# DLRM tower: order of the top-MLP ReLU and the last diagonal fill on ScalarE, with a matching TensorE wait before moment banks are reused

A Trainium2 kernel in raw Bass, reviewed for correctness before it was run.

## The reference

~~~python
import numpy as np
import jax
import jax.numpy as jnp
def _softmax(x, axis=-1):
    return jax.nn.softmax(x, axis=axis)
def _gelu(x):
    return jax.nn.gelu(x, approximate=True)
def _silu(x):
    return jax.nn.silu(x)
def _sigmoid(x):
    return jax.nn.sigmoid(x)
def _layernorm(x, axis=-1, eps=1e-05):
    m = jnp.mean(x, axis=axis, keepdims=True)
    v = jnp.var(x, axis=axis, keepdims=True)
    return (x - m) / jnp.sqrt(v + eps)
def _scatter_add(tgt, idx, src, axis=0):
    return tgt.at[idx].add(src)
def _segment_sum(src, seg, n):
    return jax.ops.segment_sum(src, seg, n)
kernel_name = 'mk_dlrm_tower_d1_rec_r8_aae74c'
def setup_inputs(seed: int=0):
    np.random.seed(seed)
    _w = jnp.asarray
    def _rec_inputs():
        import jax
        import jax.numpy as jnp
        _tk = jax.random.key(seed)
        dense_ctx = jax.random.normal(jax.random.fold_in(_tk, 190), (512, 16), jnp.float32)
        ids = jnp.stack([jax.random.randint(jax.random.fold_in(_tk, 200 + f), (512,), 0, v, jnp.int32) for f, v in enumerate([12500, 12500, 1000, 125000, 12500, 125000, 1000, 1000, 12500, 1000, 1250, 12500, 125000, 125000, 1250, 125000, 1000, 12500, 1250, 125000, 12500, 1250, 125000, 1250, 1250, 1250])], axis=1)
        tbl_0 = 0.05 * jax.random.normal(jax.random.fold_in(_tk, 500 + 0), (12500, 32), jnp.float32)
        tbl_1 = 0.05 * jax.random.normal(jax.random.fold_in(_tk, 500 + 1), (12500, 32), jnp.float32)
        tbl_2 = 0.05 * jax.random.normal(jax.random.fold_in(_tk, 500 + 2), (1000, 32), jnp.float32)
        tbl_3 = 0.05 * jax.random.normal(jax.random.fold_in(_tk, 500 + 3), (125000, 32), jnp.float32)
        tbl_4 = 0.05 * jax.random.normal(jax.random.fold_in(_tk, 500 + 4), (12500, 32), jnp.float32)
        tbl_5 = 0.05 * jax.random.normal(jax.random.fold_in(_tk, 500 + 5), (125000, 32), jnp.float32)
        tbl_6 = 0.05 * jax.random.normal(jax.random.fold_in(_tk, 500 + 6), (1000, 32), jnp.float32)
        tbl_7 = 0.05 * jax.random.normal(jax.random.fold_in(_tk, 500 + 7), (1000, 32), jnp.float32)
        tbl_8 = 0.05 * jax.random.normal(jax.random.fold_in(_tk, 500 + 8), (12500, 32), jnp.float32)
        tbl_9 = 0.05 * jax.random.normal(jax.random.fold_in(_tk, 500 + 9), (1000, 32), jnp.float32)
        tbl_10 = 0.05 * jax.random.normal(jax.random.fold_in(_tk, 500 + 10), (1250, 32), jnp.float32)
        tbl_11 = 0.05 * jax.random.normal(jax.random.fold_in(_tk, 500 + 11), (12500, 32), jnp.float32)
        tbl_12 = 0.05 * jax.random.normal(jax.random.fold_in(_tk, 500 + 12), (125000, 32), jnp.float32)
        tbl_13 = 0.05 * jax.random.normal(jax.random.fold_in(_tk, 500 + 13), (125000, 32), jnp.float32)
        tbl_14 = 0.05 * jax.random.normal(jax.random.fold_in(_tk, 500 + 14), (1250, 32), jnp.float32)
        tbl_15 = 0.05 * jax.random.normal(jax.random.fold_in(_tk, 500 + 15), (125000, 32), jnp.float32)
        tbl_16 = 0.05 * jax.random.normal(jax.random.fold_in(_tk, 500 + 16), (1000, 32), jnp.float32)
        tbl_17 = 0.05 * jax.random.normal(jax.random.fold_in(_tk, 500 + 17), (12500, 32), jnp.float32)
        tbl_18 = 0.05 * jax.random.normal(jax.random.fold_in(_tk, 500 + 18), (1250, 32), jnp.float32)
        tbl_19 = 0.05 * jax.random.normal(jax.random.fold_in(_tk, 500 + 19), (125000, 32), jnp.float32)
        tbl_20 = 0.05 * jax.random.normal(jax.random.fold_in(_tk, 500 + 20), (12500, 32), jnp.float32)
        tbl_21 = 0.05 * jax.random.normal(jax.random.fold_in(_tk, 500 + 21), (1250, 32), jnp.float32)
        tbl_22 = 0.05 * jax.random.normal(jax.random.fold_in(_tk, 500 + 22), (125000, 32), jnp.float32)
        tbl_23 = 0.05 * jax.random.normal(jax.random.fold_in(_tk, 500 + 23), (1250, 32), jnp.float32)
        tbl_24 = 0.05 * jax.random.normal(jax.random.fold_in(_tk, 500 + 24), (1250, 32), jnp.float32)
        tbl_25 = 0.05 * jax.random.normal(jax.random.fold_in(_tk, 500 + 25), (1250, 32), jnp.float32)
        _rk = jax.random.fold_in(_tk, 7)
        W_top1 = 0.0606339 * jax.random.normal(jax.random.fold_in(_tk, 801), (272, 512), jnp.float32)
        W_top2 = 0.0441942 * jax.random.normal(jax.random.fold_in(_tk, 802), (512, 256), jnp.float32)
        W_top3 = 0.0625 * jax.random.normal(jax.random.fold_in(_tk, 803), (256, 1), jnp.float32)
        b_top1 = jnp.zeros((512,), jnp.float32)
        b_top2 = jnp.zeros((256,), jnp.float32)
        return (dense_ctx, ids, tbl_0, tbl_1, tbl_2, tbl_3, tbl_4, tbl_5, tbl_6, tbl_7, tbl_8, tbl_9, tbl_10, tbl_11, tbl_12, tbl_13, tbl_14, tbl_15, tbl_16, tbl_17, tbl_18, tbl_19, tbl_20, tbl_21, tbl_22, tbl_23, tbl_24, tbl_25, W_top1, b_top1, W_top2, b_top2, W_top3)
    dense_ctx, ids, tbl_0, tbl_1, tbl_2, tbl_3, tbl_4, tbl_5, tbl_6, tbl_7, tbl_8, tbl_9, tbl_10, tbl_11, tbl_12, tbl_13, tbl_14, tbl_15, tbl_16, tbl_17, tbl_18, tbl_19, tbl_20, tbl_21, tbl_22, tbl_23, tbl_24, tbl_25, W_top1, b_top1, W_top2, b_top2, W_top3 = _rec_inputs()
    def _L0_rec_setup():
        import jax, jax.numpy as jnp
        import numpy as np
        M_FIELDS = 26
        H1 = 128
        H2 = 128
        BATCH = 256
        EMB_K = 32
        def _cin_layer(x_prev, x0, W, b):
            return jnp.einsum('bik,bjk,hij->bhk', x_prev, x0, W) + b[None, :, None]
        key = jax.random.key(seed)
        k0, k1, k2, k3, k4 = jax.random.split(key, 5)
        inputs = jax.random.normal(k0, (BATCH, M_FIELDS, EMB_K), dtype=jnp.float32)
        W1 = jax.random.normal(k1, (H1, M_FIELDS, M_FIELDS), dtype=jnp.float32) * 0.05
        b1 = jax.random.normal(k2, (H1,), dtype=jnp.float32) * 0.05
        W2 = jax.random.normal(k3, (H2, H1, M_FIELDS), dtype=jnp.float32) * 0.05
        b2 = jax.random.normal(k4, (H2,), dtype=jnp.float32) * 0.05
        return {'inputs': inputs, 'W1': W1, 'b1': b1, 'W2': W2, 'b2': b2}
    _L0_rec_all = _L0_rec_setup()
    _L0_rec_in = {k: v for k, v in _L0_rec_all.items() if k in ('W1', 'b1', 'W2', 'b2')}
    del _L0_rec_all
    return {'dense_ctx': dense_ctx, 'ids': ids, 'tbl_0': tbl_0, 'tbl_1': tbl_1, 'tbl_2': tbl_2, 'tbl_3': tbl_3, 'tbl_4': tbl_4, 'tbl_5': tbl_5, 'tbl_6': tbl_6, 'tbl_7': tbl_7, 'tbl_8': tbl_8, 'tbl_9': tbl_9, 'tbl_10': tbl_10, 'tbl_11': tbl_11, 'tbl_12': tbl_12, 'tbl_13': tbl_13, 'tbl_14': tbl_14, 'tbl_15': tbl_15, 'tbl_16': tbl_16, 'tbl_17': tbl_17, 'tbl_18': tbl_18, 'tbl_19': tbl_19, 'tbl_20': tbl_20, 'tbl_21': tbl_21, 'tbl_22': tbl_22, 'tbl_23': tbl_23, 'tbl_24': tbl_24, 'tbl_25': tbl_25, 'W_top1': W_top1, 'b_top1': b_top1, 'W_top2': W_top2, 'b_top2': b_top2, 'W_top3': W_top3, 'L0_rec_W1': _L0_rec_in['W1'], 'L0_rec_b1': _L0_rec_in['b1'], 'L0_rec_W2': _L0_rec_in['W2'], 'L0_rec_b2': _L0_rec_in['b2']}
def reference(dense_ctx, ids, tbl_0, tbl_1, tbl_2, tbl_3, tbl_4, tbl_5, tbl_6, tbl_7, tbl_8, tbl_9, tbl_10, tbl_11, tbl_12, tbl_13, tbl_14, tbl_15, tbl_16, tbl_17, tbl_18, tbl_19, tbl_20, tbl_21, tbl_22, tbl_23, tbl_24, tbl_25, W_top1, b_top1, W_top2, b_top2, W_top3, L0_rec_W1, L0_rec_b1, L0_rec_W2, L0_rec_b2):
    import jax
    import jax.numpy as jnp
    def _L0_rec_ref(inputs, W1, b1, W2, b2):
        import jax, jax.numpy as jnp
        import numpy as np
        M_FIELDS = 26
        H1 = 128
        H2 = 128
        BATCH = 256
        EMB_K = 32
        def _cin_layer(x_prev, x0, W, b):
            return jnp.einsum('bik,bjk,hij->bhk', x_prev, x0, W) + b[None, :, None]
        x1 = _cin_layer(inputs, inputs, W1, b1)
        x2 = _cin_layer(x1, inputs, W2, b2)
        res = jnp.concatenate([x1, x2], axis=1)
        return jnp.sum(res, axis=-1)
    e = jnp.stack([tbl_0[ids[:, 0]], tbl_1[ids[:, 1]], tbl_2[ids[:, 2]], tbl_3[ids[:, 3]], tbl_4[ids[:, 4]], tbl_5[ids[:, 5]], tbl_6[ids[:, 6]], tbl_7[ids[:, 7]], tbl_8[ids[:, 8]], tbl_9[ids[:, 9]], tbl_10[ids[:, 10]], tbl_11[ids[:, 11]], tbl_12[ids[:, 12]], tbl_13[ids[:, 13]], tbl_14[ids[:, 14]], tbl_15[ids[:, 15]], tbl_16[ids[:, 16]], tbl_17[ids[:, 17]], tbl_18[ids[:, 18]], tbl_19[ids[:, 19]], tbl_20[ids[:, 20]], tbl_21[ids[:, 21]], tbl_22[ids[:, 22]], tbl_23[ids[:, 23]], tbl_24[ids[:, 24]], tbl_25[ids[:, 25]]], axis=1)
    z = _L0_rec_ref(e, L0_rec_W1, L0_rec_b1, L0_rec_W2, L0_rec_b2)
    z = z.reshape(z.shape[0], -1)
    h = jnp.concatenate([z, dense_ctx], axis=1)
    h = jnp.maximum(h @ W_top1 + b_top1, 0.0)
    h = jnp.maximum(h @ W_top2 + b_top2, 0.0)
    y = h @ W_top3
    return y
_drawn_inputs = setup_inputs
def setup_inputs(seed=0):
    import zlib
    import numpy as np
    out = dict(_drawn_inputs(seed))
    spreads = {'b_top1': (0.0, 2.0), 'b_top2': (0.0, 0.8)}
    factors = {'tbl_0': 8.0,
     'tbl_1': 8.0,
     'tbl_2': 8.0,
     'tbl_3': 8.0,
     'tbl_4': 8.0,
     'tbl_5': 8.0,
     'tbl_6': 8.0,
     'tbl_7': 8.0,
     'tbl_8': 8.0,
     'tbl_9': 8.0,
     'tbl_10': 8.0,
     'tbl_11': 8.0,
     'tbl_12': 8.0,
     'tbl_13': 8.0,
     'tbl_14': 8.0,
     'tbl_15': 8.0,
     'tbl_16': 8.0,
     'tbl_17': 8.0,
     'tbl_18': 8.0,
     'tbl_19': 8.0,
     'tbl_20': 8.0,
     'tbl_21': 7.922,
     'tbl_22': 8.0,
     'tbl_23': 8.0,
     'tbl_24': 8.0,
     'tbl_25': 8.0,
     'L0_rec_W1': 8.0,
     'L0_rec_W2': 4.005,
     'dense_ctx': 5.365}
    for name, (base, spread) in spreads.items():
        noise = np.random.default_rng([zlib.crc32(name.encode()), seed]).standard_normal(out[name].shape)
        drawn = base * np.exp(spread * noise) if base else spread * noise
        out[name] = jnp.asarray(drawn.astype(out[name].dtype))
    for name, factor in factors.items():
        out[name] = (out[name] * factor).astype(out[name].dtype)
    return out
~~~

## The kernel before

This version passed the check below.

~~~python
from contextlib import ExitStack
import concourse.bass as bass
from concourse import mybir
F32 = mybir.dt.float32
I32 = mybir.dt.int32
ALU = mybir.AluOpType
ACT = mybir.ActivationFunctionType
P = 128
EMB = 32
FIELDS = 26
HALF = FIELDS // 2
SHIFTS = HALF // 2 + 1
WRAP = SHIFTS - 1
HPAIR = HALF * SHIFTS
PAIRS = 2 * HPAIR + 1
C1 = PAIRS - P
C, D = (0, 5), (5, 6)
JLOW = 11
def inside(group, first):
    f0, size = group
    rows = []
    for d in range(size):
        rows.append((first, f0, d, size - d))
        first += size - d
    return rows
PC = inside(C, HPAIR)
PD = inside(D, PC[-1][0] + 1)
PONE = PD[-1][0] + 1
PCD = PONE + 1
PE_ = [PCD + C[1] * D[1], PCD + C[1] * D[1] + JLOW + 1]
assert PONE == P - 1 and PE_[1] + HALF == PAIRS
ONE = FIELDS
JW = FIELDS + 1
J1 = JW - JLOW
H = 128
BATCH = 512
TILES = BATCH // P
QUADS = 4
GROUPS = P // QUADS
GSTEP = 4
STEPS = GROUPS // GSTEP
NSTEP = GSTEP * QUADS
COL_A = P + 64
COL_B = COL_A + HALF
PCOLS = COL_B + HALF + WRAP
M1 = 64 + HALF
GRAM = J1 // 2
GSLOTS = 4
BANDS = [(64, 0, 4, 0), (96, 4, 4, 0), (0, 8, 3, 1), (32, 11, 2, 1)]
K1 = 96 + HALF
PARTS = [(0, 13, COL_A), (13, 23, COL_B), (23, 26, COL_B + 10)]
WARM = 24
D_CTX = 16
N_TOP1 = 512
N_TOP2 = 256
MT1 = N_TOP1 // P
MT2 = N_TOP2 // P
def dlrm_tower(nc, dense_ctx, ids, tables, W_top1, b_top1, W_top2, b_top2, W_top3, W1, b1, W2, b2, out):
    with ExitStack() as ctx:
        def sb(name, shape, dt=F32):
            return ctx.enter_context(nc.sbuf_tensor(name, shape, dt))
        def sem(name):
            return ctx.enter_context(nc.semaphore(name))
        w1 = sb("w1", [P, FIELDS, FIELDS])
        w2 = sb("w2", [P, H, FIELDS])
        wt1 = sb("wt1", [P, 2, N_TOP1])
        wt1c = sb("wt1c", [D_CTX, N_TOP1])
        wt2 = sb("wt2", [P, MT1, N_TOP2])
        vec = sb("vec", [10, P])
        dctx = sb("dctx", [P, TILES, D_CTX])
        ident = sb("ident", [P, P])
        ones = sb("ones", [P, P])
        vecT = sb("vecT", [P, 10])
        b2x32 = sb("b2x32", [P, 1])
        dctxT = sb("dctxT", [D_CTX, BATCH])
        w2t = sb("w2t", [P, FIELDS, H])
        w1ab = sb("w1ab", [P, HALF, HALF])
        w1s = sb("w1s", [P, PAIRS])
        ct = [sb(f"ct{s}", [P, HALF, HALF, HALF]) for s in range(2)]
        folded = sb("folded", [P, FIELDS, PAIRS])
        v0 = sb("v0", [P, FIELDS, H])
        v1 = sb("v1", [P, GRAM, H])
        w1sT0 = sb("w1sT0", [P, H])
        w1c = sb("w1c", [P, GSLOTS, H])
        idx = [sb(f"idx{i}", [P, FIELDS], I32) for i in range(2)]
        rows = sb("rows", [P, FIELDS, EMB])
        prod = sb("prod", [P, GROUPS, PCOLS])
        diag = sb("diag", [P, GROUPS, JW, QUADS])
        t0 = sb("t0", [P, JW, P])
        t1 = sb("t1", [P, GRAM + GSLOTS, P])
        z = [sb(f"z{i}", [P, P]) for i in range(2)]
        h1 = sb("h1", [P, MT1, P])
        h2 = sb("h2", [P, MT2, P])
        y = sb("y", [1, BATCH])
        bank = [ctx.enter_context(nc.psum_tensor(f"bank{i}", [P, 512], F32)) for i in range(8)]
        MOM = [(bank[0], bank[1]), (bank[2], bank[3])]
        Z1, Z2 = bank[4], bank[5]
        L1 = [bank[6], bank[7], bank[2], bank[3]]
        L2, L2_LAST = bank[6:8], bank[4:6]
        L3 = bank[6]
        s_w1, s_w2, s_vec, s_ctx, s_wt = (sem(n) for n in ("s_w1", "s_w2", "s_vec", "s_ctx", "s_wt"))
        s_idx = [sem(f"s_idx{i}") for i in range(2)]
        s_got = [sem(f"s_got{i}") for i in range(3)]
        s_ident = sem("s_ident")
        s_pad = sem("s_pad")
        s_dv = sem("s_dv")
        s_w1s = sem("s_w1s")
        s_cross = sem("s_cross")
        s_su = sem("s_su")
        s_sf = sem("s_sf")
        s_turn = [sem(f"s_turn{i}") for i in range(3)]
        s_dup = sem("s_dup")
        s_diag = sem("s_diag")
        s_pa = sem("s_pa")
        s_pb = sem("s_pb")
        s_mom = sem("s_mom")
        s_e1 = sem("s_e1")
        s_e0 = sem("s_e0")
        s_eg = sem("s_eg")
        s_z = sem("s_z")
        s_zs = sem("s_zs")
        s_l1 = sem("s_l1")
        s_h1 = sem("s_h1")
        s_l2 = sem("s_l2")
        s_h2 = sem("s_h2")
        s_l3 = sem("s_l3")
        s_y = sem("s_y")
        s_out = sem("s_out")
        s_go = sem("s_go")
        setup = [("vec", 0, 1)]
        setup += [("w2t", j, min(4, FIELDS - j)) for j in range(0, FIELDS, 4)]
        setup += [("fold", j, 2) for j in range(0, FIELDS, 2)]
        setup += [("ctA", x, min(3, HALF - x)) for x in range(0, HALF, 3)]
        setup += [("ctB", x, min(3, HALF - x)) for x in range(0, HALF, 3)]
        setup += [("ctx", 0, TILES)]
        setup += [("wabT", b, n) for _, b, n, _ in BANDS]
        setup += [("w1sT", 0, 2)]
        setup += [("v0", j, min(4, FIELDS - j)) for j in range(HALF, FIELDS, 4)]
        before = len(setup)
        setup += [("v1", x, min(4, J1 - 1 - x)) for x in range(0, J1 - 1, 4)]
        setup += [("v0", j, min(4, HALF - j)) for j in range(0, HALF, 4)]
        where = {}
        for q, (kind, first, n) in enumerate(setup):
            where[kind, first] = q + 1
        done = {kind: where[kind, first] for kind, first, n in setup}
        ring = where["w1sT", 0]
        setup_bank = [q % 6 for q in range(ring)] + [4, 5, 6, 7] + [6 + q % 2 for q in range(len(setup) - before)]
        assert len(setup_bank) == len(setup)
        def freed(q):
            return max([p + 1 for p in range(q) if setup_bank[p] == setup_bank[q]], default=0)
        block = ctx.enter_context(nc.Block())
        @block.sync
        def _(sp):
            ids_v = ids.rearrange("(t p) f -> t p f", p=P)
            for i in range(2):
                sp.dma_start(idx[i][:], ids_v[i]).then_inc(s_idx[i], 16)
            sp.dma_start(w1[:], W1).then_inc(s_w1, 16)
            sp.dma_start(w2[:, 0:H // 2, :], W2[:, 0:H // 2, :]).then_inc(s_w2, 16)
            sp.dma_start(wt1[:], W_top1[0:2 * H, :].rearrange("(c p) n -> p c n", p=P)).then_inc(s_wt, 16)
            sp.dma_start(wt1c[:], W_top1[2 * H:2 * H + D_CTX, :]).then_inc(s_wt, 16)
            sp.dma_start(wt2[:], W_top2.rearrange("(c p) n -> p c n", p=P)).then_inc(s_wt, 16)
            for i in range(2):
                for part, (f0, f1, _) in enumerate(PARTS):
                    sp.wait_ge(s_got[part], 16 * (f1 - f0) * (i + 1))
                sp.dma_start(idx[i][:], ids_v[2 + i]).then_inc(s_idx[i], 16)
            sp.wait_ge(s_y, 1 + TILES)
            sp.dma_start(out.rearrange("(o b) c -> o (b c)", o=1), y[:]).then_inc(s_out, 16)
            sp.wait_ge(s_out, 16)
        @block.gpsimd
        def _(pool):
            nc.gpsimd.memset(ones[:], 1.0).then_inc(s_ident, 1)
            pool.wait_ge(s_ident, 1)
            nc.gpsimd.affine_select(out=ident[:], in_=ones[:], compare_op=ALU.is_equal, fill=0.0, base=0,
                                    pattern=[[-1, P]], channel_multiplier=1).then_inc(s_ident, 1)
            with nc.gpsimd.Fori(0, TILES // 2) as u:
                for i in range(2):
                    pool.wait_ge(s_idx[i], u * 16 + 16)
                    for part, (f0, f1, _) in enumerate(PARTS):
                        pool.wait_ge(s_turn[part], u * 2 + i + 1)
                        pool.sem_inc(s_go, 1)
                        for f in range(f0, f1):
                            pool.indirect_dma_start(
                                rows[:, f, :], None, tables[f],
                                bass.IndirectOffsetOnAxis(ap=idx[i][:, f:f + 1], axis=0)).then_inc(s_got[part], 16)
        @block.tensor
        def _(pe):
            pe.sem_inc(s_mom, STEPS)
            pe.sem_inc(s_z, 2)
            pe.sem_inc(s_y, 1)
            pe.wait_ge(s_ident, 2)
            for _ in range(WARM):
                nc.tensor.matmul(bank[7][:, 0:P], ident[:], ident[:], start=True, stop=True)
            def make(q):
                kind, x0, n = setup[q]
                ps = bank[setup_bank[q]]
                if freed(q):
                    pe.wait_ge(s_sf, freed(q))
                if kind == "vec":
                    pe.wait_ge(s_vec, 80)
                    mm = nc.tensor.transpose(ps[:, 0:10], vec[:], ident[0:10, 0:10])
                elif kind == "ctx":
                    pe.wait_ge(s_ctx, 16)
                    for i in range(n):
                        mm = nc.tensor.transpose(ps[0:D_CTX, i * P:(i + 1) * P], dctx[:, i, :], ident[:])
                elif kind == "w2t":
                    if x0 == 0:
                        pe.wait_ge(s_w2, 32)
                    for i in range(n):
                        mm = nc.tensor.transpose(ps[:, i * H:(i + 1) * H], w2[:, :, x0 + i], ident[:])
                elif kind == "fold":
                    if x0 == 0:
                        pe.wait_ge(s_w1s, 2)
                        pe.wait_ge(s_sf, done["w2t"])
                    for i in range(n):
                        mm = nc.tensor.matmul(ps[:, i * PAIRS:(i + 1) * PAIRS], w2t[:, x0 + i, :], w1s[:],
                                              start=True, stop=True)
                elif kind in ("ctA", "ctB"):
                    lo = 0 if kind == "ctA" else HALF
                    rhs = w1ab[:] if kind == "ctA" else w1ab[:].rearrange("h b a -> h a b")
                    for i in range(n):
                        mm = nc.tensor.matmul(ps[:, i * HALF * HALF:(i + 1) * HALF * HALF], w2t[:, lo + x0 + i, :], rhs,
                                              start=True, stop=True)
                elif kind == "wabT":
                    for i in range(n):
                        mm = nc.tensor.transpose(ps[0:HALF, i * H:(i + 1) * H], w1ab[:, x0 + i, :], ident[:])
                elif kind == "w1sT":
                    nc.tensor.transpose(ps[:, 0:H], w1s[:, 0:P], ident[:])
                    mm = nc.tensor.transpose(ps[0:C1, H:2 * H], w1s[:, P:PAIRS], ident[:])
                elif kind == "v0":
                    if x0 in (0, HALF):
                        pe.wait_ge(s_cross, 2 if x0 else 3)
                    for i in range(n):
                        mm = nc.tensor.transpose(ps[:, i * H:(i + 1) * H], folded[:, x0 + i, 0:P], ident[:])
                elif kind == "v1":
                    for i in range(n):
                        mm = nc.tensor.transpose(ps[0:C1, i * H:(i + 1) * H], folded[:, JLOW + x0 + i, P:PAIRS], ident[:])
                mm.then_inc(s_su, 1)
            def moments(t):
                pe.wait_ge(s_diag, t * 12 + 12)
                pe.wait_ge(s_pa, t + 1)
                for s in range(STEPS):
                    m0, m1 = MOM[s % 2]
                    pe.wait_ge(s_pb, t * STEPS + s + 1)
                    if s >= 2:
                        pe.wait_ge(s_e0, t * STEPS + s - 1)
                        pe.wait_ge(s_eg, t * STEPS + s - 1)
                    for g in range(GSTEP):
                        G = s * GSTEP + g
                        mov = diag[:, G, :, :].rearrange("p j r -> p (j r)")
                        nc.tensor.matmul(m0[:, g * P:g * P + JW * QUADS], prod[:, G, 0:P], mov, start=True, stop=True)
                        mm = nc.tensor.matmul(m1[0:M1, g * J1 * QUADS:(g + 1) * J1 * QUADS], prod[:, G, P:P + M1],
                                              mov[:, JLOW * QUADS:], start=True, stop=True)
                    mm.then_inc(s_mom, 1)
            def z2_b(t):
                pe.wait_ge(s_e0, t * STEPS + STEPS)
                for j in range(HALF, FIELDS):
                    nc.tensor.matmul(Z2[:, 0:P], v0[:, j, :], t0[:, j, :], start=j == HALF, stop=False)
            def z2_second_chunk():
                for x in range(GRAM):
                    k = slice(0, C1 if x == GRAM - 1 else 64 + C1)
                    nc.tensor.matmul(Z2[:, 0:P], v1[k, x, :], t1[k, x, :], start=False, stop=False)
            def z1(t):
                nc.tensor.matmul(Z1[:, 0:P], w1sT0[:], t0[:, ONE, :], start=True, stop=False)
                pe.wait_ge(s_eg, t * STEPS + STEPS)
                for x in range(GSLOTS):
                    mm = nc.tensor.matmul(Z1[:, 0:P], w1c[0:K1, x, :], t1[0:K1, GRAM + x, :], start=False,
                                          stop=x == GSLOTS - 1)
                mm.then_inc(s_z, 1)
            def z2_a():
                for j in range(HALF):
                    mm = nc.tensor.matmul(Z2[:, 0:P], v0[:, j, :], t0[:, j, :], start=False, stop=j == HALF - 1)
                mm.then_inc(s_z, 1)
            def chunk(m):
                return slice(m * P, (m + 1) * P)
            def mlp1(t):
                pe.wait_ge(s_y, t + 1)
                for m in range(MT1):
                    nc.tensor.matmul(L1[m][:, 0:P], wt1c[:, chunk(m)], dctxT[:, bass.ds(t * P, P)], start=True, stop=False)
                for c in range(2):
                    pe.wait_ge(s_zs, t * 2 + c + 1)
                    for m in range(MT1):
                        mm = nc.tensor.matmul(L1[m][:, 0:P], wt1[:, c, chunk(m)], z[c][:], start=False, stop=c == 1)
                        if c == 1:
                            mm.then_inc(s_l1, 1)
            def mlp2(t, banks):
                for c in range(MT1):
                    pe.wait_ge(s_h1, t * MT1 + c + 1)
                    for m in range(MT2):
                        mm = nc.tensor.matmul(banks[m][:, 0:P], wt2[:, c, chunk(m)], h1[:, c, :], start=c == 0,
                                              stop=c == MT1 - 1)
                        if c == MT1 - 1:
                            mm.then_inc(s_l2, 1)
            def mlp3(t):
                for c in range(MT2):
                    pe.wait_ge(s_h2, t * MT2 + c + 1)
                    mm = nc.tensor.matmul(L3[0:1, 0:P], vecT[:, 8 + c:9 + c], h2[:, c, :], start=c == 0, stop=c == MT2 - 1)
                mm.then_inc(s_l3, 1)
            for q in range(before):
                make(q)
            pe.wait_ge(s_sf, ring)
            pe.wait_ge(s_pad, 1)
            moments(0)
            for q in range(before, done["v1"]):
                make(q)
            z2_b(0)
            z1(0)
            for q in range(done["v1"], len(setup)):
                make(q)
            z2_second_chunk()
            pe.wait_ge(s_sf, len(setup))
            z2_a()
            pe.wait_ge(s_wt, 48)
            mlp1(0)
            with nc.tensor.Fori(1, TILES) as t:
                moments(t)
                mlp2(t - 1, L2)
                z2_b(t)
                z1(t)
                mlp3(t - 1)
                z2_second_chunk()
                z2_a()
                mlp1(t)
            mlp2(TILES - 1, L2_LAST)
            mlp3(TILES - 1)
        @block.scalar
        def _(act):
            act.dma_start(w2[:, H // 2:H, :], W2[:, H // 2:H, :]).then_inc(s_w2, 16)
            act.dma_start(vec[0:1, :], b1.rearrange("(o n) -> o n", o=1)).then_inc(s_vec, 16)
            act.dma_start(vec[1:2, :], b2.rearrange("(o n) -> o n", o=1)).then_inc(s_vec, 16)
            act.dma_start(vec[2:6, :], b_top1.rearrange("(o n) -> o n", n=P)).then_inc(s_vec, 16)
            act.dma_start(vec[6:8, :], b_top2.rearrange("(o n) -> o n", n=P)).then_inc(s_vec, 16)
            act.dma_start(vec[8:10, :], W_top3.rearrange("(o n) c -> o (n c)", n=P)).then_inc(s_vec, 16)
            act.dma_start(dctx[:], dense_ctx.rearrange("(t p) c -> p t c", p=P)).then_inc(s_ctx, 16)
            def take(q):
                kind, x0, n = setup[q]
                ps = bank[setup_bank[q]]
                act.wait_ge(s_su, q + 1)
                if kind == "vec":
                    ins = nc.scalar.copy(vecT[:], ps[:, 0:10])
                elif kind == "ctx":
                    ins = nc.scalar.copy(dctxT[:].rearrange("c (t g r) -> c t r g", t=TILES, r=QUADS),
                                         ps[0:D_CTX, 0:BATCH].rearrange("c (t r g) -> c t r g", t=TILES, r=QUADS))
                elif kind == "w2t":
                    ins = nc.scalar.copy(w2t[:, x0:x0 + n, :], ps[:, 0:n * H].rearrange("p (j h) -> p j h", h=H))
                elif kind == "fold":
                    ins = nc.scalar.copy(folded[:, x0:x0 + n, :],
                                         ps[:, 0:n * PAIRS].rearrange("p (j q) -> p j q", q=PAIRS))
                elif kind in ("ctA", "ctB"):
                    ins = nc.scalar.copy(ct[kind == "ctB"][:, x0:x0 + n, :, :].rearrange("p x b a -> p (x b a)"),
                                         ps[:, 0:n * HALF * HALF])
                elif kind == "wabT":
                    if x0 == 0:
                        act.wait_ge(s_pad, 1)
                    band, slot = next((band, slot) for band, b, _, slot in BANDS if b == x0)
                    ins = nc.scalar.copy(w1c[band:band + HALF, slot:slot + n, :],
                                         ps[0:HALF, 0:n * H].rearrange("p (j h) -> p j h", h=H))
                elif kind == "w1sT":
                    nc.scalar.copy(w1sT0[:], ps[:, 0:H])
                    ins = nc.scalar.copy(w1c[0:C1, 0, :], ps[0:C1, H:2 * H])
                elif kind == "v0":
                    ins = nc.scalar.copy(v0[:, x0:x0 + n, :], ps[:, 0:n * H].rearrange("p (j h) -> p j h", h=H))
                elif kind == "v1":
                    if x0 == 0:
                        act.wait_ge(s_pad, 1)
                    src = ps[0:C1, 0:n * H].rearrange("p (j h) -> p j h", h=H)
                    slot = x0 // 2
                    nc.scalar.copy(v1[0:C1, slot:slot + (n + 1) // 2, :], src[:, 0:n:2, :])
                    ins = nc.scalar.copy(v1[64:64 + C1, slot:slot + n // 2, :], src[:, 1:n:2, :])
                ins.then_inc(s_sf, 1)
            def fill_diag(t, parts):
                act.wait_ge(s_mom, t * STEPS + STEPS)
                for part in parts:
                    f0, f1, col = PARTS[part]
                    act.wait_ge(s_turn[part], t + 2)
                    for r in range(QUADS):
                        q = slice(32 * r, 32 * r + 32)
                        nc.scalar.copy(diag[q, :, f0:f1, r], prod[q, :, col:col + f1 - f0]).then_inc(s_diag, 1)
            def copy_moments(t):
                for s in range(STEPS):
                    m0, m1 = MOM[s % 2]
                    n = slice(s * NSTEP, (s + 1) * NSTEP)
                    act.wait_ge(s_mom, t * STEPS + STEPS + s + 1)
                    if s == 0:
                        act.wait_ge(s_z, t * 2 + 2)
                    def view(m, p, js, width):
                        return m[0:p, 0:GSTEP * width].rearrange("p (g j r) -> p j g r", g=GSTEP, r=QUADS)[:, js]
                    def dst(x, p0, p, js):
                        return x[p0:p0 + p, js, n].rearrange("p j (g r) -> p j g r", r=QUADS)
                    w = J1 * QUADS
                    nc.scalar.copy(dst(t1, 0, C1, slice(0, GRAM)), view(m1, C1, slice(0, J1, 2), w))
                    nc.scalar.copy(dst(t1, 64, C1, slice(0, GRAM - 1)), view(m1, C1, slice(1, J1 - 1, 2), w))
                    nc.scalar.copy(dst(t1, 0, C1, slice(GRAM, GRAM + 1)),
                                   view(m1, C1, slice(J1 - 1, J1), w)).then_inc(s_e1, 1)
                    nc.scalar.copy(dst(t0, 0, P, slice(0, JW)), view(m0, P, slice(0, JW), P)).then_inc(s_e0, 1)
            def copy_z1(t):
                act.wait_ge(s_z, t * 2 + 3)
                nc.scalar.copy(z[0][:], Z1[:, 0:P]).then_inc(s_zs, 1)
            def copy_z2(t):
                act.wait_ge(s_z, t * 2 + 4)
                nc.scalar.activation(z[1][:], Z2[:, 0:P], ACT.Identity, bias=b2x32[:, 0:1]).then_inc(s_zs, 1)
            def relu1(t):
                for m in range(MT1):
                    act.wait_ge(s_l1, t * MT1 + m + 1)
                    nc.scalar.activation(h1[:, m, :], L1[m][:, 0:P], ACT.Relu, bias=vecT[:, 2 + m:3 + m]).then_inc(s_h1, 1)
            def relu2(t, banks):
                for m in range(MT2):
                    act.wait_ge(s_l2, t * MT2 + m + 1)
                    nc.scalar.activation(h2[:, m, :], banks[m][:, 0:P], ACT.Relu,
                                         bias=vecT[:, 6 + m:7 + m]).then_inc(s_h2, 1)
            def copy_y(t):
                act.wait_ge(s_l3, t + 1)
                nc.scalar.copy(y[0:1, bass.ds(t * P, P)].rearrange("p (r g) -> p r g", r=QUADS),
                               L3[0:1, 0:P].rearrange("p (g r) -> p r g", r=QUADS)).then_inc(s_y, 1)
            for q in range(done["fold"]):
                take(q)
            act.wait_ge(s_pad, 1)
            fill_diag(0, [0])
            for q in range(done["fold"], ring):
                take(q)
            fill_diag(0, [1, 2])
            for q in range(ring, before):
                take(q)
            copy_moments(0)
            for q in range(before, len(setup)):
                take(q)
            fill_diag(1, [0])
            copy_z1(0)
            fill_diag(1, [1])
            copy_z2(0)
            relu1(0)
            fill_diag(1, [2])
            with nc.scalar.Fori(1, TILES - 1) as t:
                copy_moments(t)
                relu2(t - 1, L2)
                copy_y(t - 1)
                fill_diag(t + 1, [0])
                copy_z1(t)
                fill_diag(t + 1, [1])
                copy_z2(t)
                relu1(t)
                fill_diag(t + 1, [2])
            copy_moments(TILES - 1)
            relu2(TILES - 2, L2)
            copy_y(TILES - 2)
            copy_z1(TILES - 1)
            copy_z2(TILES - 1)
            relu1(TILES - 1)
            relu2(TILES - 1, L2_LAST)
            copy_y(TILES - 1)
        @block.vector
        def _(dve):
            chain = [0]
            def link(ins):
                chain[0] += 1
                ins.then_inc(s_dv, 1)
            def linked():
                dve.wait_ge(s_dv, chain[0])
            for part in range(3):
                dve.sem_inc(s_turn[part], 1)
            dve.wait_ge(s_w1, 16)
            nc.vector.tensor_tensor(w1ab[:], w1[:, 0:HALF, HALF:FIELDS].rearrange("h a b -> h b a"),
                                    w1[:, HALF:FIELDS, 0:HALF], ALU.add).then_inc(s_w1s, 1)
            w1f = w1[:].rearrange("h i l -> h (i l)")
            step = FIELDS + 1
            def diagonal(i, l, n):
                a = i * FIELDS + l
                return w1f[:, a:a + (n - 1) * step + 1:step]
            for d in range(SHIFTS):
                c, k, o = d * HALF, HALF - d, HALF
                if d == 0:
                    nc.vector.tensor_copy(w1s[:, c:c + HALF], diagonal(o, o, HALF))
                    continue
                nc.vector.tensor_tensor(w1s[:, c:c + k], diagonal(o, o + d, k), diagonal(o + d, o, k), ALU.add)
                nc.vector.tensor_tensor(w1s[:, c + k:c + HALF], diagonal(o + k, o, d), diagonal(o, o + k, d), ALU.add)
            for c, o, d, n in PC + PD:
                if d == 0:
                    nc.vector.tensor_copy(w1s[:, c:c + n], diagonal(o, o, n))
                else:
                    nc.vector.tensor_tensor(w1s[:, c:c + n], diagonal(o, o + d, n), diagonal(o + d, o, n), ALU.add)
            nc.vector.tensor_tensor(w1s[:, PCD:PE_[0]].rearrange("h (c d) -> h c d", d=D[1]), w1[:, 0:D[0], D[0]:JLOW],
                                    w1[:, D[0]:JLOW, 0:D[0]].rearrange("h d c -> h c d"), ALU.add)
            for x, c in zip((JLOW, JLOW + 1), PE_):
                nc.vector.tensor_tensor(w1s[:, c:c + x], w1[:, x, 0:x], w1[:, 0:x, x], ALU.add)
                nc.vector.tensor_copy(w1s[:, c + x:c + x + 1], w1[:, x, x:x + 1])
            dve.wait_ge(s_sf, where["vec", 0])
            nc.vector.tensor_scalar(b2x32[:], vecT[:, 1:2], float(EMB), None, ALU.mult)
            nc.vector.tensor_copy(w1s[:, PONE:PONE + 1], vecT[:, 0:1]).then_inc(s_w1s, 1)
            link(nc.vector.memset(w1c[:], 0.0))
            link(nc.vector.memset(v1[32:64, :, :], 0.0))
            link(nc.vector.memset(prod[:, :, PAIRS:COL_A], 0.0))
            link(nc.vector.memset(prod[:, :, PONE], 1.0))
            link(nc.vector.memset(diag[:], 0.0))
            link(nc.vector.memset(t1[:, GRAM:GRAM + GSLOTS, :], 0.0))
            link(nc.vector.memset(t1[32:64, 0:GRAM, :], 0.0))
            linked()
            for r in range(QUADS):
                ins = nc.vector.memset(diag[32 * r:32 * r + 32, :, ONE, r], 1.0)
            ins.then_inc(s_pad, 1)
            def fields_in(t, part):
                f0, f1, col = PARTS[part]
                dve.wait_ge(s_got[part], (t + 1) * (16 * (f1 - f0)))
                nc.vector.transpose(prod[:, :, col:col + f1 - f0].rearrange("p g f -> p f g"),
                                    rows[:, f0:f1, :]).then_inc(s_turn[part], 1)
            def half_a(t):
                dve.wait_ge(s_mom, t * STEPS + STEPS)
                fields_in(t, 0)
                dve.wait_ge(s_turn[0], t + 2)
                products_a(nc.vector, prod).then_inc(s_pa, 1)
            def half_b(t):
                fields_in(t, 1)
                dve.wait_ge(s_turn[1], t + 2)
                nc.vector.tensor_copy(prod[:, :, COL_B + HALF:COL_B + HALF + WRAP],
                                      prod[:, :, COL_B:COL_B + WRAP]).then_inc(s_dup, 1)
                fields_in(t, 2)
            def steps(t, between=()):
                dve.wait_ge(s_turn[2], t + 2)
                dve.wait_ge(s_dup, t + 1)
                for s in range(STEPS + 2):
                    if s < STEPS:
                        products_b(nc.vector, prod, s * GSTEP, GSTEP).then_inc(s_pb, 1)
                    if between and 2 <= s < STEPS:
                        add(*between[s - 2])
                    if s >= 2:
                        m1 = MOM[s % 2][1]
                        dve.wait_ge(s_mom, t * STEPS + STEPS + s - 1)
                        dve.wait_ge(s_e1, t * STEPS + s - 1)
                        if s == 2:
                            dve.wait_ge(s_z, t * 2 + 2)
                        n = slice((s - 2) * NSTEP, (s - 1) * NSTEP)
                        for p0, b, nb, slot in BANDS:
                            ins = nc.vector.tensor_copy(
                                t1[p0:p0 + HALF, GRAM + slot:GRAM + slot + nb, n].rearrange("p j (g r) -> p j g r", r=QUADS),
                                m1[64:64 + HALF, 0:GSTEP * J1 * QUADS].rearrange(
                                    "p (g j r) -> p j g r", g=GSTEP, r=QUADS)[:, HALF - JLOW + b:HALF - JLOW + b + nb])
                        ins.then_inc(s_eg, 1)
            def add(terms, second, last):
                if second:
                    linked()
                for dest, *term in terms:
                    if term[second] is not None:
                        ins = nc.vector.tensor_tensor(dest, dest, term[second], ALU.add)
                if last:
                    ins.then_inc(s_cross, 1)
                else:
                    link(ins)
            half_a(0)
            dve.wait_ge(s_sf, where["fold", HALF - 1])
            low = low_terms(folded)
            add(low, 0, False)
            add(low, 1, True)
            dve.wait_ge(s_sf, done["ctA"])
            cross = cross_a(folded, ct[0])
            add(cross, 0, False)
            add(cross, 1, True)
            half_b(0)
            cross = cross_b(folded, ct[1])
            dve.wait_ge(s_sf, done["ctB"])
            third = -(-len(cross) // 3)
            steps(0, [(cross[x * third:(x + 1) * third], second, second == 1 and x == 2)
                      for second in range(2) for x in range(3)])
            with nc.vector.Fori(1, TILES) as t:
                half_a(t)
                half_b(t)
                steps(t)
def with_dims(ap, *dims):
    return bass.AP(tensor=ap.tensor, offset=ap.offset, ap=[list(ap.ap[0])] + [list(d) for d in dims])
def weight(folded, j, pair, *dims):
    return with_dims(folded[:, j, pair:pair + 1], *[(dj * PAIRS + dp, n) for dj, dp, n in dims])
def low_terms(folded):
    terms = []
    nd = D[1]
    for col, o, d, n in PC:
        terms.append((weight(folded, D[0], col, (1, 0, nd), (0, 1, n)),
                      weight(folded, o + d, PCD + o * nd, (0, 1, nd), (1, nd, n)),
                      weight(folded, o, PCD + (o + d) * nd, (0, 1, nd), (1, nd, n)) if d else None))
    for col, o, d, n in PD:
        terms.append((weight(folded, 0, col, (1, 0, C[1]), (0, 1, n)),
                      weight(folded, o + d, PCD, (0, nd, C[1]), (1, 1, n)),
                      weight(folded, o, PCD + d, (0, nd, C[1]), (1, 1, n)) if d else None))
    e_src = (0, PE_[1] - PE_[0], 2)
    e_dst = (1, 0, 2)
    for col, o, d, n in PC + PD:
        terms.append((weight(folded, JLOW, col, e_dst, (0, 1, n)),
                      weight(folded, o + d, PE_[0] + o, e_src, (1, 1, n)),
                      weight(folded, o, PE_[0] + o + d, e_src, (1, 1, n)) if d else None))
    terms.append((weight(folded, JLOW, PCD, e_dst, (0, nd, C[1]), (0, 1, nd)),
                  weight(folded, D[0], PE_[0], e_src, (0, 1, C[1]), (1, 0, nd)),
                  weight(folded, 0, PE_[0] + D[0], e_src, (1, 0, C[1]), (0, 1, nd))))
    terms.append((weight(folded, JLOW, PE_[0], e_dst, (0, 1, JLOW)),
                  weight(folded, 0, PE_[0] + JLOW, e_src, (1, 0, JLOW)), None))
    terms.append((weight(folded, JLOW + 1, PE_[1], (0, 1, JLOW)),
                  weight(folded, 0, PE_[1] + JLOW + 1, (1, 0, JLOW)), None))
    return terms
def crossed(ct, x, a, *dims):
    return with_dims(ct[:, x, 0, a:a + 1], (HALF, HALF), *[(dx * HALF * HALF + da, n) for dx, da, n in dims])
def cross_a(folded, ct):
    def dest(col, *dims):
        return weight(folded, HALF, col, (1, 0, HALF), *dims)
    terms = []
    for col, o, d, n in PC + PD:
        terms.append((dest(col, (0, 1, n)), crossed(ct, o + d, o, (1, 1, n)),
                      crossed(ct, o, o + d, (1, 1, n)) if d else None))
    terms.append((dest(PCD, (0, D[1], C[1]), (0, 1, D[1])),
                  crossed(ct, D[0], 0, (0, 1, C[1]), (1, 0, D[1])),
                  crossed(ct, 0, D[0], (1, 0, C[1]), (0, 1, D[1]))))
    for x, col in zip((JLOW, JLOW + 1), PE_):
        terms.append((dest(col, (0, 1, x + 1)), crossed(ct, x, 0, (0, 1, x + 1)), None))
        terms.append((dest(col, (0, 1, x)), None, crossed(ct, 0, x, (1, 0, x))))
    return terms
def cross_b(folded, ct):
    terms = []
    for d in range(SHIFTS):
        for i, n, up in ((0, HALF - d, d), (HALF - d, d, d - HALF)):
            if n:
                terms.append((weight(folded, 0, d * HALF + i, (1, 0, HALF), (0, 1, n)),
                              crossed(ct, i + up, i, (1, 1, n)), crossed(ct, i, i + up, (1, 1, n)) if d else None))
    return terms
def products_a(eng, prod):
    def field(f, n=1):
        return prod[:, :, COL_A + f:COL_A + f + n]
    for col, o, d, n in PC + PD:
        eng.tensor_tensor(prod[:, :, col:col + n], field(o, n), field(o + d, n), ALU.mult)
    start = field(0)
    eng.tensor_tensor(prod[:, :, PCD:PE_[0]].rearrange("p g (c d) -> p g c d", d=D[1]),
                      with_dims(start, (PCOLS, GROUPS), (1, C[1]), (0, D[1])),
                      with_dims(field(D[0]), (PCOLS, GROUPS), (0, C[1]), (1, D[1])), ALU.mult)
    for x, col in zip((JLOW, JLOW + 1), PE_):
        ins = eng.tensor_tensor(prod[:, :, col:col + x + 1], field(0, x + 1),
                                with_dims(field(x), (PCOLS, GROUPS), (0, x + 1)), ALU.mult)
    return ins
def products_b(eng, prod, g0, groups):
    dst = prod[:, g0:g0 + groups, 0:HPAIR].rearrange("p g (d i) -> p g d i", i=HALF)
    start = prod[:, g0:g0 + groups, COL_B:COL_B + HALF]
    left = with_dims(start, (PCOLS, groups), (0, SHIFTS), (1, HALF))
    right = with_dims(start, (PCOLS, groups), (1, SHIFTS), (1, HALF))
    return eng.tensor_tensor(dst, left, right, ALU.mult)
NAMES = (["dense_ctx", "ids"] + [f"tbl_{i}" for i in range(FIELDS)]
         + ["W_top1", "b_top1", "W_top2", "b_top2", "W_top3", "L0_rec_W1", "L0_rec_b1", "L0_rec_W2", "L0_rec_b2"])
def kernel(**inputs):
    import numpy as _np
    import concourse.bacc as _bacc
    from concourse import mybir as _mybir
    from concourse.bass_utils import run_bass_kernel_spmd as _run
    nc = _bacc.Bacc("TRN2", target_bir_lowering=False, num_devices=1)
    arrays, aps = {}, {}
    for name in NAMES:
        a = _np.ascontiguousarray(inputs[name])
        arrays[f"in_{name}_dram"] = a
        aps[name] = nc.dram_tensor(f"in_{name}_dram", a.shape, _mybir.dt.from_np(a.dtype), kind="ExternalInput").ap()
    out = nc.dram_tensor("out_0_dram", (BATCH, 1), _mybir.dt.float32, kind="ExternalOutput").ap()
    dlrm_tower(nc, aps["dense_ctx"], aps["ids"], [aps[f"tbl_{i}"] for i in range(FIELDS)],
               aps["W_top1"], aps["b_top1"], aps["W_top2"], aps["b_top2"], aps["W_top3"],
               aps["L0_rec_W1"], aps["L0_rec_b1"], aps["L0_rec_W2"], aps["L0_rec_b2"], out)
    r = _run(nc, [arrays], core_ids=[0])
    return r.results[0]["out_0_dram"]
~~~

## The change

TensorE can begin the next tile's moment matmuls only when all twelve diagonal copies of that tile are done. The change puts the last group of those copies ahead of the four first-layer ReLUs on ScalarE, so that moments start sooner and the ReLUs overlap the first moment step. Two of the first-layer PSUM banks are also the second moment pair, so TensorE now waits for the ReLUs directly, on `s_h1`, before step 1. `s_h1` is pre-charged by `MT1` so that the same formula also serves tile 0, and the waits in `mlp2` are shifted to match.

~~~diff
--- before.py
+++ after.py
@@ -186,8 +186,9 @@
         def _(pe):
             pe.sem_inc(s_mom, STEPS)
             pe.sem_inc(s_z, 2)
             pe.sem_inc(s_y, 1)
+            pe.sem_inc(s_h1, MT1)
             pe.wait_ge(s_ident, 2)
             for _ in range(WARM):
                 nc.tensor.matmul(bank[7][:, 0:P], ident[:], ident[:], start=True, stop=True)
             def make(q):
@@ -240,8 +241,10 @@
                 pe.wait_ge(s_pa, t + 1)
                 for s in range(STEPS):
                     m0, m1 = MOM[s % 2]
                     pe.wait_ge(s_pb, t * STEPS + s + 1)
+                    if s == 1:
+                        pe.wait_ge(s_h1, (t + 1) * MT1)
                     if s >= 2:
                         pe.wait_ge(s_e0, t * STEPS + s - 1)
                         pe.wait_ge(s_eg, t * STEPS + s - 1)
                     for g in range(GSTEP):
@@ -283,9 +286,9 @@
                         if c == 1:
                             mm.then_inc(s_l1, 1)
             def mlp2(t, banks):
                 for c in range(MT1):
-                    pe.wait_ge(s_h1, t * MT1 + c + 1)
+                    pe.wait_ge(s_h1, (t + 1) * MT1 + c + 1)
                     for m in range(MT2):
                         mm = nc.tensor.matmul(banks[m][:, 0:P], wt2[:, c, chunk(m)], h1[:, c, :], start=c == 0,
                                               stop=c == MT1 - 1)
                         if c == MT1 - 1:
@@ -426,20 +429,20 @@
             fill_diag(1, [0])
             copy_z1(0)
             fill_diag(1, [1])
             copy_z2(0)
+            fill_diag(1, [2])
             relu1(0)
-            fill_diag(1, [2])
             with nc.scalar.Fori(1, TILES - 1) as t:
                 copy_moments(t)
                 relu2(t - 1, L2)
                 copy_y(t - 1)
                 fill_diag(t + 1, [0])
                 copy_z1(t)
                 fill_diag(t + 1, [1])
                 copy_z2(t)
+                fill_diag(t + 1, [2])
                 relu1(t)
-                fill_diag(t + 1, [2])
             copy_moments(TILES - 1)
             relu2(TILES - 2, L2)
             copy_y(TILES - 2)
             copy_z1(TILES - 1)
~~~

## The check

The check is the build for the chip, then a run in the instruction-level simulator with its race detector on. The run must end, and the outputs must be finite and agree with the reference within bounds. The ways it can end:

A. it passes
B. a data race: two accesses to the same memory (SBUF, PSUM or DRAM) that nothing orders, a PSUM bank conflict among them
C. a semaphore race: a wait that different increments can meet, or an increment or clear that is not ordered with a wait and can change what the wait sees
D. deadlock or hang: instructions wait on each other for ever, whether the build finds the cycle, the simulator stops, or the run times out
E. NaN or inf turns up in an output or on the way
F. wrong values: finite, but they differ from the reference by more than the check allows
G. a read of memory that was never written or still holds another tile's data, or an access out of bounds
H. the build refuses the kernel: no space, an operand or instruction that the hardware rules do not allow, or a check of the builder such as low-precision accumulation
I. the chip stops the program with an error

## The review, before the run

**What the old order protected.** `moments(t)` opens with `pe.wait_ge(s_diag, t * 12 + 12)`. Before the change, the last four of those increments came after `relu1(t-1)`, so the wait also proved that the ReLUs had left `L1 = [bank[6], bank[7], bank[2], bank[3]]`. That proof is gone, so each use of it needs a replacement.

**Banks 2 and 3 (least trusted place).** `MOM[1]` is `(bank[2], bank[3])`, first written at s = 1. Step 0 writes only banks 0 and 1, which `relu1` never touches. At s = 1 TensorE now runs `pe.wait_ge(s_h1, (t + 1) * MT1)`.
- The pre-charge is 4 and each `relu1` adds 4.
- t = 0 needs 4, which the pre-charge meets.
- t = 1 needs 8, met by `relu1(0)`.
- t = 3 needs 16, met by 4 + 12.

The wait is exact: no later ReLU can supply the count, because `relu1(t)` needs `s_l1` from `mlp1(t)`, which follows on TensorE.

**Banks 6 and 7.** `mlp2(t - 1, L2)` starts bank 7 at c = 0, after a wait that alone proves only that ReLU chunk 0 is done, while chunk 1 reads bank 7. In the loop `mlp2` follows `moments(t)`, whose step 1 has already waited for all four chunks. The final `mlp2(TILES - 1, L2_LAST)` uses banks 4 and 5. These were freed when `mlp1` waited for both `s_zs` counts.

**`mlp2` counts.** For tile k the wait is `(k + 1) * MT1 + c + 1`, which is pre-charge 4 plus 4k plus c + 1. The last wait is 20 and the final total is 4 + 16 = 20.

**Semaphore ordering.** `s_h1` now has increments from TensorE and ScalarE. The TensorE one is issued first, and every ScalarE one follows an `s_l1` wait that TensorE raises later, so they are ordered. `s_y` already has this shape: a TensorE pre-charge, ScalarE increments and TensorE waits.

**Deadlock.** `fill_diag(t + 1, [2])` waits for `s_mom` of `moments(t)` and for `s_turn[2] >= t + 3`.
- That turn comes from `fields_in(t+1, 2)` on VectorE, which needs the gathers and `s_mom`, and nothing from `relu1(t)`.
- ScalarE then reaches `relu1(t)`, whose `s_l1` was raised by `mlp1(t)`, before TensorE enters `moments(t+1)`.
- TensorE blocked at s = 1 therefore waits only for work that can run.
- VectorE in `steps` waits for moment step 0 and `s_e1`. The `s_e1` copy follows `relu1` on ScalarE. There is no cycle.

**Other uses of the old ordering.**
- `copy_z1` and `copy_z2` still precede the last fill, and `Z1`/`Z2` are rewritten only after the `s_diag` wait.
- `h1` is overwritten by `relu1(t)` after `s_l1` of `mlp1(t)`, which follows the reads of `mlp2(t-1)` on TensorE.
- `diag` is written only after `moments(t)` ends, through `s_mom`.
- `prod` field columns are overwritten only after `moments(t)`, which waited for all fills of tile t.
- VectorE reads of bank 3 are still gated by `s_mom` and `s_e1`. TensorE reuse is gated by `s_eg`, and across tiles by the `s_eg` wait in `z1`.
- `copy_y` and `L3` in bank 6 keep `pe.wait_ge(s_y, t + 1)`.

**Trip counts.** ScalarE peels tile 0, loops t = 1 and 2, then finishes tile 3. Fills for tiles 1 to 3 and ReLUs for tiles 0 to 3 each occur once, in both the peeled and looped code.

**Build, memory and numerics.** There is no new tile, operand, shape or arithmetic. The new wait takes an expression of the loop variable like its neighbours, and steps with s >= 2 already have three waits. Values and initialisation are unchanged from the passing version.

Chances: A 94%, B 2%, C 1%, D 1%, E 0.3%, F 0.7%, G 0.3%, H 0.5%, I 0.2%.

Forecast: A

## The result

The version passed the check.

## An earlier try

An earlier version of this change failed with a data race:

~~~text
PsumBankConflict: PSUM bank conflict (core 0): Activation READ(bank2) and the earlier PE WRITE(bank2) both use PSUM bank 2, partitions 0-31, and nothing orders them: the earlier instruction is PE instruction #287 and engine Activation is only synchronized with PE instructions through #277. Two engines may not access one 2048-byte PSUM bank within the same 32-partition quadrant at the same time, reads included and whether or not their bytes overlap (here partitions 0-127 on PE and 0-127 on Activation): the bank is one single-ported RAM per partition and the hardware does not arbitrate. On trn2 the NEFF runs to completion and NRT reports TRAINIUM_NC_ERROR_TYPE_PSUM_COLLISION (NRT_EXEC_COMPLETED_WITH_ERR, code 1004), a colliding read can return corrupted data and a colliding Activation or DVE write is mostly dropped; measured for every pairing of a PE write, an Activation read or write and a DVE read or write in one block, clean across quadrants and across banks. Order the two with a semaphore wait, or put them on different banks. (neuron-cc's scheduler fences such pairs, in a pass concourse does not run; Tile serializes the accesses to each PSUM bank.)
[cut]
~~~

From that version to this one:

~~~diff
--- before.py
+++ after.py
@@ -187,6 +187,7 @@
             pe.sem_inc(s_mom, STEPS)
             pe.sem_inc(s_z, 2)
             pe.sem_inc(s_y, 1)
+            pe.sem_inc(s_h1, MT1)
             pe.wait_ge(s_ident, 2)
             for _ in range(WARM):
                 nc.tensor.matmul(bank[7][:, 0:P], ident[:], ident[:], start=True, stop=True)
@@ -241,6 +242,8 @@
                 for s in range(STEPS):
                     m0, m1 = MOM[s % 2]
                     pe.wait_ge(s_pb, t * STEPS + s + 1)
+                    if s == 1:
+                        pe.wait_ge(s_h1, (t + 1) * MT1)
                     if s >= 2:
                         pe.wait_ge(s_e0, t * STEPS + s - 1)
                         pe.wait_ge(s_eg, t * STEPS + s - 1)
@@ -284,7 +287,7 @@
                             mm.then_inc(s_l1, 1)
             def mlp2(t, banks):
                 for c in range(MT1):
-                    pe.wait_ge(s_h1, t * MT1 + c + 1)
+                    pe.wait_ge(s_h1, (t + 1) * MT1 + c + 1)
                     for m in range(MT2):
                         mm = nc.tensor.matmul(banks[m][:, 0:P], wt2[:, c, chunk(m)], h1[:, c, :], start=c == 0,
                                               stop=c == MT1 - 1)
~~~

## Which parts matter

Each of these was run through the same check:

- the change without its part at lines 190 to 190 (from `pe.wait_ge(s_ident, 2)`) of the kernel before: deadlocked ("DeadlockException: Deadlock detected! / simulate(): machine quiescent with 49 timeline(s) still parked — deadlock: /   core 0 I-1448: parked on SemWait { wait: SyncWait { sync_type: semaphore, id: 124, ant_name: Some("s_mom"), wait_mode: sem_ge_imm, wait_value: Some(10), wait_reg: None }, receive_overhead_ns: 11 }")
- the change without its part at lines 244 to 244 (from `if s >= 2:`) of the kernel before: failed with a data race ("PsumBankConflict: PSUM bank conflict (core 0): Activation READ(bank2) and the earlier PE WRITE(bank2) both use PSUM bank 2, partitions 0-31, and nothing orders them: the earlier instruction is PE instruction #287 and engine Activation is only synchronized with PE instructions through #277. Two engines may not access one 2048-byte PSUM bank within the same 32-partition quadrant at the same time, reads included and whether or not their bytes overlap (here partitions 0-127 on PE and 0-127 on Activation): the bank is one single-ported RAM per partition and t")
- the change without its part at lines 287 to 287 (from `pe.wait_ge(s_h1, t * MT1 + c + 1)`) of the kernel before: failed with a data race ("RaceCondition: Single-core race (core 0) / WRITE(h1) without proper synchronization with prior op READ(h1) which is PE instruction #655, but this WRITE is only synchronized with PE instructions through #650. / Prior Instruction I-851 :  PE Matmult out=[dt.float32@bank5_set:[[512, 128], [1, 128]]] in=[dt.float32@h1_set:[[512, 128], [1, 128]], dt.float32@wt2_set+128:[[1024, 128], [1, 128]]] start_tensor_calc=True stop_tensor_calc=False tile_size=(128, 128) tile_position=(0, 0) ")

## Why

**The moment banks at step 1.** `L1 = [bank[6], bank[7], bank[2], bank[3]]` shares banks 2 and 3 with `MOM[1]`. With `fill_diag(t + 1, [2])` ahead of `relu1(t)` on ScalarE, the `s_diag` wait no longer proves that the ReLUs have read those banks. The replacement is `pe.wait_ge(s_h1, (t + 1) * MT1)` at `s == 1`, the first step that writes them. The earlier try, and the run without this wait, both fail with the bank 2 conflict between PE instruction #287 and an Activation read.

The numbers can be counted in matmuls and transposes:
- Before the loop there are 24 warm-up, 139 setup, 64 moment and 51 others (13 + 5 + 8 + 13 + 12), 278 in all. So #278 is the last matmul of `mlp1(0)`, and #277 is the one for m = 2.
- `moments(1)` step 0 takes #279 to #286. Therefore #287 is the first matmul of step 1, into bank 2.
- The reader is chunk 2 of `relu1(0)`, which waits only for the m = 2 matmul.

Steps from 2 on were already covered. They wait for `s_e0` of the current tile, whose copies follow the previous ReLUs on ScalarE. That ordering also covers banks 6 and 7 in the looped `mlp2`, besides the new wait.

**The pre-charge.** Tile 0 has no earlier ReLUs, yet `moments(0)` step 1 waits for `s_h1` to reach 4. `pe.sem_inc(s_h1, MT1)` supplies that. Without it, TensorE stops at step 1 of `moments(0)`. `relu1(0)` cannot help: it needs `s_l1` from `mlp1(0)`, which comes later on TensorE. The run without it deadlocked with a wait for `s_mom` to reach 10. The counter starts at 8 and step 0 makes it 9, so 10 is exactly the step 1 that never ran.

**The shifted `mlp2` wait.** A pre-charge makes every old threshold four too low. With `t * MT1 + c + 1`, the last tile would wait for 13 to 16, while the pre-charge and tiles 0 to 2 already give 16. Inside the loop the slip is hidden, because `moments(t)` has waited for all the previous tile's ReLUs before `mlp2(t - 1, L2)` starts. `mlp2(TILES - 1, L2_LAST)` has no `moments` between `mlp1(TILES - 1)` and itself.

The run without the shift failed there. Each loop trip has 125 matmuls, so `mlp1(TILES - 1)` ends at 278 + 375 = #653, and #650 is its m = 0 matmul. #655 is then the second matmul of the last `mlp2`: chunk 0, m = 1, output in bank 5, as the message says. It reads `h1` before the ReLU has written it.

**No new cycle.** For tile 0 the pre-charge meets the wait. When TensorE waits at step 1 of a later tile t, it has already passed `s_diag`, so ScalarE has finished `fill_diag(t, [2])`. Next on ScalarE is `relu1(t - 1)`, and its `s_l1` was raised by `mlp1(t - 1)`, earlier on TensorE. `products_b` for step 1 is issued on VectorE without waiting for a later moment step.

**Not settled.** No run shows the time saved. A wait for s == 1 placed at another step was not run.

## On a chip

The pass rests on ordering in the simulator; no chip run is shown, so the speed gain from overlapping the ReLUs with step 0 is open. The Trainium skill's "PSUM — Partial Sum Buffer" says the hardware does not arbitrate a shared bank and quadrant, so on a chip the step 1 writes to banks 2 and 3 depend on the `s_h1` wait to stay clear of the previous tile's ReLUs. By the code, the `s_h1` increments that stand for real work are attached to the ACTIVATE instructions.

## The review in hindsight

The forecast was right. The deciding step was to ask what the old order had proved: the `s_diag` wait "also proved that the ReLUs had left" banks 2 and 3. The review then checked that step 0 stays on banks 0 and 1, and that 4, 8 and 16 match the pre-charge plus finished ReLUs. The place it trusted least is where the earlier try raced.

One thing was left thin. For the `mlp2` shift it gave only the arithmetic and did not say which call depends on it. The run without the shift shows that it is the final `mlp2(TILES - 1, L2_LAST)`, the only one with no `moments` between it and `mlp1` of the same tile. Its conclusion there still holds.

## What to carry to other kernels

When work is moved behind a signal, list everything that the signal proved by program order, and check for each buffer or bank that some wait still covers the first place that reuses it. When a semaphore is pre-charged so that one formula serves the first trip, shift every other wait on that semaphore by the same amount. Check the peeled first and last calls apart from the loop: here a missing pre-charge blocks the first tile, and an unshifted wait fails at the last call, where no other wait hides it.
